# A change to a kernel

A Trainium2 kernel in raw Bass. Each change is traced through the code before it is run; then its result is given, and at the end why.

## The inputs

From the reference program:

~~~python
kernel_name = 'mk_macaron_d4_jaxref_r8_a52e1c'
~~~

The reference program's inputs, by name, type and shape:

~~~text
L0_attn_x: float32 [8, 256, 128]
L0_attn_w_qkv: float32 [128, 384]
L0_attn_w_out: float32 [128, 128]
L0_ffn_wqkv: float32 [2, 128, 1536]
L0_ffn_q_scale: float32 [2, 64]
L0_ffn_k_scale: float32 [2, 64]
L0_ffn_wo: float32 [2, 512, 128]
L0_ffn_ln_g: float32 [2, 128]
L0_ffn_ln_b: float32 [2, 128]
L0_ffn_w1: float32 [2, 128, 682]
L0_ffn_b1: float32 [2, 682]
L0_ffn_w2: float32 [2, 341, 128]
L0_ffn_b2: float32 [2, 128]
L1_attn_w_qkv: float32 [128, 384]
L1_attn_b_qkv: float32 [384]
L1_attn_w_out: float32 [128, 128]
L1_attn_b_out: float32 [128]
L1_ffn_W_fc: float32 [512, 128]
L1_ffn_W_proj: float32 [128, 512]
L2_attn_random_phases: float32 [128]
L2_attn_W_mag: float32 [128, 128]
L2_attn_b_mag: float32 [128]
L2_attn_W_q: float32 [128, 128]
L2_attn_b_q: float32 [128]
L2_attn_ln_g: float32 [512]
L2_attn_ln_b: float32 [512]
L2_attn_W1: float32 [256, 512]
L2_attn_b1: float32 [256]
L2_attn_W2: float32 [128, 256]
L2_attn_b2: float32 [128]
L2_ffn_W: float32 [128, 128]
L2_ffn_b: float32 [128]
L2_ffn_V_r: float32 [128, 32]
L2_ffn_C: float32 [128, 32]
L3_attn_gamma: float32 [128]
L3_attn_w_qkva: float32 [384, 128]
L3_ffn_ln1_g: float32 [128]
L3_ffn_ln1_b: float32 [128]
L3_ffn_ln2_g: float32 [128]
L3_ffn_ln2_b: float32 [128]
L3_ffn_mha_wq: float32 [2, 128, 16, 8]
L3_ffn_mha_bq: float32 [2, 16, 8]
L3_ffn_mha_wk: float32 [2, 128, 16, 8]
L3_ffn_mha_bk: float32 [2, 16, 8]
L3_ffn_mha_wv: float32 [2, 128, 16, 8]
L3_ffn_mha_bv: float32 [2, 16, 8]
L3_ffn_mha_wo: float32 [2, 16, 8, 128]
L3_ffn_mha_bo: float32 [2, 128]
L3_ffn_mha_rw: float32 [128, 2]
L3_ffn_mha_rb: float32 [2]
L3_ffn_ffn_rw: float32 [128, 8]
L3_ffn_ffn_rb: float32 [8]
L3_ffn_fw1: float32 [8, 128, 256]
L3_ffn_fw2: float32 [8, 256, 128]
~~~

## The kernel

This version passes the check below. Parts that the changes do not touch are left out, as marked.

~~~python
from contextlib import ExitStack
import numpy as np
import concourse.bass as bass
from concourse import mybir
F32 = mybir.dt.float32
BF16 = mybir.dt.bfloat16
U32 = mybir.dt.uint32
ALU = mybir.AluOpType
ACT = mybir.ActivationFunctionType
AXX = mybir.AxisListType.X
P = 128
BATCH, SEQ = 8, 256
TOKENS = BATCH * SEQ
CHUNK = 512
NCHUNK = TOKENS // CHUNK
PER = CHUNK // SEQ
BANK = 512
BANKS = 8
# ... lines 19 to 24 stand in the diff
HEADS, KD = 16, P // 16
M_EXPERTS, EXPERTS, TOP_K, FF = 2, 8, 2, 2 * P
RANK = 32
def packed(parts):
    at, out = 0, {}
    for name, columns in parts:
# ... lines 31 to 33 left out
COLUMNS = ([f"L0_{n}{l}_{h}" for l in range(DEPTH) for n in ("qs", "ks") for h in range(2)] + [f"L0_{n}{l}" for l in range(DEPTH) for n in ("lg", "lb", "b2")]
# ... lines 35 to 38 left out
           + ["bo0", "bo1", "partition"] + [f"{x}{a}" for a in ("L1_0", "L3_0", "L3_1") for x in "qkv"] + [ "eps5", "eps6", "eps8", "zero"])
COL = {n: i for i, n in enumerate(COLUMNS)}
ROUTE = M_EXPERTS + EXPERTS
CONST, CONST_N = packed([("ident", P), ("center", P), ("mean", P),
                         ("cos_q", SEQ), ("sin_q", SEQ), ("cos_k", SEQ), ("sin_k", SEQ),
                         ("pos", SEQ), ("headsum", 32), ("meanrow", 16), ("dft_k1", P), ("dft_k2", P), ("dft_v1", P), ("dft_v2", P),
# ... lines 45 to 47 left out
PARTS, STACKS = 3, 4
# ... lines 49 to 64 left out
        self.sem, self.base = sem, base
# ... lines 66 to 69 left out
        self.eng, self.sem, self.n = eng, sem, 0
    def did(self, inst):
        inst.then_inc(self.sem, 1)
        self.n += 1
    def wait_ge(self):
        self.eng.wait_ge(self.sem, self.n)
class Arena:
    def __init__(self, whole, columns):
        self.whole, self.columns, self.used = whole, columns, 0
    def take(self, columns, rows=P):
        at = self.used
        self.used += columns
        assert self.used <= self.columns, (self.used, self.columns)
        return self.whole[0:rows, at:at + columns]
    def take_bf16(self, columns, rows=P):
        return self.take((columns + 1) // 2, rows).bitcast(BF16)
def seqs(ap, n=PER):
    return ap.rearrange("p (b s) -> p b s", b=n)
def table(ap, n=PER):
    return ap.unsqueeze(1).to_broadcast([ap.shape[0], n, SEQ])
def chunk(c):
    return slice(c * CHUNK, (c + 1) * CHUNK)
class Kern:
    def __init__(self, nc, ctx, ins, out):
# ... lines 94 to 104 left out
        self.probs = self.sbuf("probs", [P, 16 * BATCH])
        self.arena_n = 28032 + 10 * P + P
        self.whole = self.sbuf("arena", [P, self.arena_n])
        self.ps = ctx.enter_context(nc.psum_tensor("ps", [P, BANKS, BANK], F32))
        self.scratch = nc.dram_tensor("scratch", (STACKS, 2 * (PARTS + 2), P, SEQ), BF16, kind="Internal").ap()
# ... lines 110 to 114 left out
        self.vector_step, self.scalar_step, self.pool_step = (self.sem(n) for n in ("vector_step", "scalar_step", "pool_step"))
# ... lines 116 to 132 left out
    def K(self, name):
        at, n = CONST[name]
        return self.const[:, at:at + n]
    def C(self, name):
        return self.cols[:, COL[name]:COL[name] + 1]
    def wp(self, group, name):
        at, n = W[group][name]
        return self.wt[group][:, at:at + n]
    def mm(self, o, lhsT, rhs, start=True, stop=True):
        return self.nc.tensor.matmul(o, lhsT, rhs, start=start, stop=stop, skip_group_check=True)
# ... lines 143 to 146 left out
    def sig(self, name, per):
        return self.k.flag(name, per)
    def wait_ge(self, eng, flag, n):
        if n > 0:
            eng.wait_ge(flag.sem, flag.at(n))
# ... lines 152 to 161 left out
class Norm(Stage):
    def __init__(self, k, src, dst, eps, sq, sd, scale=None, shift=None):
        super().__init__(k, "norm")
        self.src, self.dst, self.eps, self.sq, self.sd, self.scale, self.shift = src, dst, eps, sq, sd, scale, shift
        self.centered, self.squared, self.summed = self.sig("centered", NCHUNK), self.sig("squared", NCHUNK), self.sig("summed", NCHUNK)
        self.logged, self.inverted = self.sig("logged", NCHUNK), self.sig("inverted", NCHUNK)
        self.done = self.sig("done", NCHUNK)
    def sig(self, name, per):
        return self.k.flag(f"norm_{name}", per)
    def wait_done(self, eng, c):
        self.wait_ge(eng, self.done, c + 1)
    def tensor(self, eng, src_ready=None):
        k, ps = self.k, self.k.ps
        for c in range(NCHUNK + 1):
            if c < NCHUNK:
                if src_ready is not None:
                    src_ready(eng, c)
                k.mm(ps[:, 2 * c, :], k.K("center"), self.src[:, chunk(c)]).then_inc(self.centered.sem, 1)
            if c > 0:
                self.wait_ge(eng, self.squared, c)
                k.mm(ps[:, 2 * c - 1, :], k.K("mean"), self.sq[:, chunk(c - 1)]).then_inc(self.summed.sem, 1)
    def scalar(self, eng):
        k, ps, S = self.k, self.k.ps, self.k.nc.scalar
        S.preload_act_table_set("natural_log_exp_and_others")
        for c in range(NCHUNK + 1):
            if c < NCHUNK:
                self.wait_ge(eng, self.centered, c + 1)
                S.activation(self.sq[:, chunk(c)], ps[:, 2 * c, :], ACT.Square).then_inc(self.squared.sem, 1)
            if c > 0:
                sd = self.sd[:, chunk(c - 1)]
                self.wait_ge(eng, self.summed, c)
                S.activation(sd, ps[:, 2 * c - 1, :], ACT.Ln, bias=k.C(self.eps)).then_inc(self.logged.sem, 1)
                self.wait_ge(eng, self.logged, c)
                S.activation(sd, sd, ACT.Exp, scale=-0.5).then_inc(self.inverted.sem, 1)
    def vector(self, eng, ch):
        k, ps, V = self.k, self.k.ps, self.k.nc.vector
        for c in range(NCHUNK):
            self.wait_ge(eng, self.inverted, c + 1)
            d = self.dst[:, chunk(c)]
            if self.scale is None:
                h = V.tensor_tensor(d, ps[:, 2 * c, :], self.sd[:, chunk(c)], ALU.mult)
            else:
                ch.did(V.scalar_tensor_tensor(d, ps[:, 2 * c, :], k.C(self.scale), self.sd[:, chunk(c)], ALU.mult, ALU.mult))
                ch.wait_ge()
                h = V.tensor_scalar(d, d, k.C(self.shift), None, ALU.add)
# ... lines 207 to 213 left out
class L0Norm(Stage):
# ... lines 215 to 218 left out
        self.norm.tensor(eng)
    def scalar(self, eng, ch):
        self.norm.scalar(eng)
# ... lines 222 to 228 stand in the diff
        self.l, self.w = l, f"L0f{l}"
        self.H = [a.take(CHUNK) for _ in range(2)]
# ... lines 231 to 237 stand in the diff
        self.probT = [a.take(2 * SEQ).rearrange("p (j t s) -> p j t s", j=2, t=2) for _ in range(4)]
        self.oT = [a.take(4 * SEQ).rearrange("p (j s) -> p j s", j=4) for _ in range(2)]
        self.rn = [a.take(64).rearrange("p (x m) -> p x m", x=4) for _ in range(2)]
        self.mx, self.negm, self.total, self.rinv = ([a.take(8) for _ in range(2)] for _ in range(4))
# ... lines 242 to 249 stand in the diff
        self.exped, self.inverted, self.scaled, self.turned, self.turn_copied = (
            self.sig(n, 2 * G) for n in ("exped", "inverted", "scaled", "turned", "turn_copied"))
        self.summed, self.added = self.sig("summed", BATCH), self.sig("added", BATCH)
    def steps(self):
        for G in range(-4, self.GROUPS + 3):
# ... lines 255 to 257 left out
    def live(self, G):
        return 0 <= G < self.GROUPS
    def project(self, eng, c, i):
        k, n = self.k, self.BLOCKS * c + i
# ... lines 262 to 264 left out
        if i < 2:
            self.wait_ge(eng, self.v_copied, self.TILES * c - 1 + i)
        else:
            self.wait_ge(eng, self.squared, n - 1)
# ... lines 269 to 290 stand in the diff
        b, g, at = G // 2, G % 2, G // 2 % PER * SEQ
        y = self.y[b // PER % 2]
        self.wait_ge(eng, self.placed, self.BLOCKS * (b // PER) + 4)
        self.wait_ge(eng, self.normed, G + 1)
# ... lines 295 to 297 left out
        for half in range(2):
            for j in range(4):
                rows = slice(32 * j, 32 * j + 32)
# ... lines 301 to 312 stand in the diff
        if p:
            self.wait_ge(eng, self.turn_copied, q)
        else:
            self.wait_ge(eng, self.o_copied, G)
        self.wait_ge(eng, self.added, (G - 1) // 2)
        for j in range(2):
            for t in range(2):
                o = k.nc.tensor.transpose(k.ps[:, 6, (2 * j + t) * P:(2 * j + t + 1) * P], self.prob[G % 2][:, 2 * p + j, t, :], k.K("ident"))
        o.then_inc(self.turned.sem, 1)
    def weigh(self, eng, G):
# ... lines 323 to 329 stand in the diff
            for x, (t, s0, n) in enumerate(((0, 0, P), (1, 0, WINDOW), (1, WINDOW, WINDOW))):
                for j in range(2):
                    h, at = 4 * g + 2 * p + j, p * SEQ + t * P + s0
                    o = mm(k.ps[L0_DIM * j:L0_DIM * (j + 1), 6, at:at + n], va[:, x, h * L0_DIM:(h + 1) * L0_DIM], pt[:, j, t, s0:s0 + n])
        o.then_inc(self.weighed.sem, 1)
    def sum_heads(self, eng, b):
        k = self.k
        self.wait_ge(eng, self.o_copied, min(2 * b + 3, self.GROUPS))
# ... lines 338 to 340 left out
    def tensor(self, eng, ch):
        k, ps = self.k, self.k.ps
        if self.r < DEPTH:
            eng.wait_ge(k.loaded[self.w], 16)
        for G, c, r in self.steps():
            ahead = c < NCHUNK
            if self.live(G):
# ... lines 348 to 363 stand in the diff
                    o = k.nc.tensor.transpose(ps[:, 7, x * P:(x + 1) * P], self.sums[:, x * P:(x + 1) * P], k.K("ident"))
                o.then_inc(self.columned.sem, 1)
            if ahead and r == 3:
                self.spread_norms(eng, c, 0)
# ... lines 368 to 380 stand in the diff
        self.wait_ge(eng, self.normed, 2 * (PER * c + b))
        for g in range(2):
            for t in range(2):
                at, wide = g * SEQ + t * P, (2 * t + g) * P
                o = k.nc.tensor.transpose(k.ps[:, 7, at:at + P], self.sq[b][:, wide:wide + P], k.K("ident"))
        o.then_inc(self.spread.sem, 1)
    def piece(self, eng, c, r, n):
# ... lines 388 to 394 stand in the diff
        rn = self.rn[b // PER % 2]
        if p == 0:
            self.wait_ge(eng, self.topped, G + 1)
        self.wait_ge(eng, self.turned, 2 * (G - 2) + p + 1)
        for j in (2 * p, 2 * p + 1):
            for t in range(2):
                at = 2 * j + t
                o = S.activation(self.prob[G % 2][:, j, t, :], k.ps[:, j, t * P:(t + 1) * P], ACT.Exp, bias=self.negm[G % 2][:, at:at + 1],
                                 scale=rn[:, 2 * (b % PER) + t, 4 * g + j:4 * g + j + 1], accum_out=self.total[G % 2][:, at:at + 1])
        o.then_inc(self.exped.sem, 1)
# ... lines 405 to 423 stand in the diff
            if ahead and r < 2:
                self.square(eng, c, 4 * r)
                self.square(eng, c, 4 * r + 1)
# ... lines 427 to 435 stand in the diff
                self.wait_ge(eng, self.summed, b - 1)
                S.activation(self.oT[b % 2][:, 2 * g:2 * g + 2, :], ps[:, 6, :].rearrange("p (j s) -> p j s", j=2), ACT.Copy).then_inc(self.o_copied.sem, 1)
            if ahead and r < 2:
# ... lines 439 to 442 left out
    def rotate(self, eng, c, i):
        n = self.BLOCKS * c + i
        self.wait_ge(eng, self.projected, n + 1)
        self.wait_ge(eng, self.squared, n + 1)
        self.wait_ge(eng, self.placed, 2 * ((n - 3) // 2 + 1))
        x = self.k.ps[:, 4 + i % 2, :].rearrange("p (b s) -> p b s", b=PER).unsqueeze(1).to_broadcast([P, 2, PER, SEQ])
# ... lines 449 to 458 stand in the diff
        self.k.nc.vector.tensor_copy(self.probT[q % 4].rearrange("p j t s -> p (j t s)"), self.k.ps[:, 6, :]).then_inc(self.turn_copied.sem, 1)
    def invert(self, eng, ch, q):
        G, at = q // 2, q % 2 * 4
        self.wait_ge(eng, self.exped, q + 1)
        self.k.nc.vector.reciprocal(self.rinv[G % 2][:, at:at + 4], self.total[G % 2][:, at:at + 4]).then_inc(self.inverted.sem, 1)
    def shift_high(self, eng, c):
        self.wait_ge(eng, self.valued, self.TILES * (c - 1))
        dv, sv = seqs(self.H[c % 2][64:P, :]), seqs(self.k.X0[64:P, chunk(c)])
        V = self.k.nc.vector
        V.memset(dv[:, :, 0:1], 0.0)
        V.tensor_copy(dv[:, :, 1:SEQ], sv[:, :, 0:SEQ - 1]).then_inc(self.high_shifted.sem, 1)
    def vector(self, eng, ch):
        k, ps, V, l = self.k, self.k.ps, self.k.nc.vector, self.l
        self.shift_high(eng, 0)
        for x, name in enumerate("qk"):
            cos, sin = k.K(f"cos_{name}"), k.K(f"sin_{name}")
            for half in range(2):
                tab, col = self.tabs[2 * x + half], k.C(f"L0_{name}s{l}_{half}")
                V.tensor_scalar(tab[:, 0, :], cos, col, None, ALU.mult)
                t = V.tensor_scalar(tab[:, 1, :], sin, col, -1.0 if half else 1.0, ALU.mult, ALU.mult)
        ch.did(t)
        ch.wait_ge()
        for G, c, r in self.steps():
            ahead = c < NCHUNK
            if self.live(G):
                b, g = G // 2, G % 2
                rq = self.rn[b // PER % 2][:, 2 * (b % PER):2 * (b % PER) + 2, 4 * g:4 * g + 4].rearrange("p t j -> p j t")
# ... lines 486 to 490 left out
            b = self.batch_at(G)
            if b is not None:
# ... lines 493 to 504 stand in the diff
                self.norm_keys(eng, c, 0)
# ... lines 506 to 527 stand in the diff
            self.wait_ge(eng, self.spread, PER * c + b + 1)
            self.wait_ge(eng, self.placed, self.BLOCKS * (c + 1))
            sp = self.k.ps[:, 7, g * SEQ:(g + 1) * SEQ].unsqueeze(1).to_broadcast([P, 2, SEQ])
            self.k.nc.vector.tensor_tensor(kb, kb, sp, ALU.mult).then_inc(self.normed.sem, 1)
    def read_piece(self, eng, c, r, n):
# ... lines 533 to 539 stand in the diff
        y = self.y[c % 2]
        self.wait_ge(eng, self.rotated, 2 * z + 2)
        self.wait_ge(eng, self.scored, 4 * (c - 1))
        G.tensor_tensor(y[:, i, :], first[:, 0, :], second[:, 1, :], ALU.add).then_inc(self.placed.sem, 1)
        G.tensor_tensor(y[:, i + 1, :], second[:, 0, :], first[:, 1, :], ALU.add).then_inc(self.placed.sem, 1)
    def scale(self, eng, q):
        G, p = q // 2, q % 2
        pr = self.prob[G % 2][:, 2 * p:2 * p + 2].rearrange("p j t s -> p (j t) s")
        rinv = self.rinv[G % 2][:, 4 * p:4 * p + 4].unsqueeze(2).to_broadcast([P, 4, P])
        self.wait_ge(eng, self.inverted, q + 1)
# ... lines 550 to 559 stand in the diff
            if ahead and r == 3:
                self.widen(eng, c, 0)
                self.widen(eng, c, 1)
            if ahead and r < 2:
                self.place(eng, 4 * c + 2 * r)
            if self.live(G):
                self.scale(eng, 2 * G)
            if ahead and r < 2:
# ... lines 568 to 573 stand in the diff
        a = self.arena
        self.l, self.w, self.last = l, f"L0f{l}", last
        self.H2, self.N2 = a.take(TOKENS), a.take(TOKENS)
        self.norm = Norm(k, self.H2, self.N2, "eps5", a.take(TOKENS), a.take(TOKENS), f"L0_lg{l}", f"L0_lb{l}")
        self.g = [a.take(CHUNK) for _ in range(2)]
        self.hh = [a.take(3 * CHUNK) for _ in range(2)]
# ... lines 580 to 582 left out
    def tensor(self, eng, ch):
        k, ps, mm = self.k, self.k.ps, self.k.mm
# ... lines 585 to 589 left out
        for c in range(NCHUNK):
# ... lines 591 to 603 left out
            for j, (at, n) in enumerate(HID_BLOCKS):
                m = mm(ps[:, ob, :], w2[0:n, j * P:(j + 1) * P], self.hh[c % 2][0:n, j * CHUNK:(j + 1) * CHUNK], start=j == 0, stop=j == 2)
            m.then_inc(self.down.sem, 1)
    def scalar(self, eng, ch):
        k, ps, S = self.k, self.k.ps, self.k.nc.scalar
# ... lines 609 to 611 left out
        for c in range(NCHUNK):
            for j, (at, n) in enumerate(HID_BLOCKS):
# ... lines 614 to 616 left out
                S.activation(self.g[j % 2][0:n, :], ps[0:n, 2 * (j % 2) + 1, :], ACT.Gelu,
                             bias=k.C(f"L0_b1{self.l}_{3 + j}")[0:n, :]).then_inc(self.gelued.sem, 1)
    def vector(self, eng, ch):
        k, ps, V = self.k, self.k.ps, self.k.nc.vector
# ... lines 621 to 623 left out
        for c in range(NCHUNK):
            cs = chunk(c)
            self.wait_ge(eng, self.down, c - 1)
            for j, (at, n) in enumerate(HID_BLOCKS):
                self.wait_ge(eng, self.gelued, 3 * c + j + 1)
                V.scalar_tensor_tensor(self.hh[c % 2][0:n, j * CHUNK:(j + 1) * CHUNK], ps[0:n, 2 * (j % 2), :],
                                       k.C(f"L0_b1{self.l}_{j}")[0:n, :], self.g[j % 2][0:n, :], ALU.add, ALU.mult).then_inc(self.gated.sem, 1)
            self.wait_ge(eng, self.down, c + 1)
            x = V.scalar_tensor_tensor(k.X0[:, cs], ps[:, 4 + c % 2, :], k.C(f"L0_b2{self.l}"), k.X0[:, cs], ALU.add, ALU.add)
# ... lines 633 to 636 left out
class L0Scan(Stage):
# ... lines 638 to 648 left out
    def tensor(self, eng, ch):
        k, ps, mm = self.k, self.k.ps, self.k.mm
# ... lines 651 to 654 left out
        for i, (wn, dn) in enumerate((("kT", "dft_k1"), ("kT", "dft_k2"), ("vT", "dft_v1"), ("vT", "dft_v2"), ("qT", "dft_v1"), ("qT", "dft_v2"))):
            mm(ps[:, i // 4, (i % 4) * P:(i % 4 + 1) * P], k.wp("L0a", wn), k.K(dn))
        mm(ps[:, 1, 2 * P:3 * P], k.K("idft1"), k.wp("L0a", "out"))
        mm(ps[:, 1, 3 * P:4 * P], k.K("idft2"), k.wp("L0a", "out")).then_inc(self.folded.sem, 1)
# ... lines 659 to 678 left out
        k, ps, S = self.k, self.k.ps, self.k.nc.scalar
# ... lines 680 to 687 left out
    def vector(self, eng, ch):
        k, ps, V = self.k, self.k.ps, self.k.nc.vector
# ... lines 690 to 692 left out
        ch.did(V.memset(seqs(self.keep, BATCH)[:, :, 0:1], 0.0))
# ... lines 694 to 714 left out
class Spike(Stage):
    def __init__(self, k):
# ... lines 717 to 720 left out
        self.relu = [a.take(4 * CHUNK) for _ in range(2)]
        self.y, self.mem, self.u, self.acc = (a.take(TOKENS) for _ in range(4))
        self.up, self.relued, self.squared = (self.sig(n, 4 * NCHUNK) for n in ("up", "relued", "squared"))
        self.down, self.copied = self.sig("down", NCHUNK), self.sig("copied", NCHUNK)
    def tensor(self, eng, ch):
        k, ps, mm = self.k, self.k.ps, self.k.mm
# ... lines 727 to 729 left out
        for c in range(NCHUNK):
# ... lines 731 to 737 left out
            for j in range(4):
                self.wait_ge(eng, self.squared, 4 * c + j + 1)
                m = mm(ps[:, ob, :], k.wp("L1f", "projT")[:, j * P:(j + 1) * P], self.relu[c % 2][:, j * CHUNK:(j + 1) * CHUNK], start=j == 0, stop=j == 3)
            m.then_inc(self.down.sem, 1)
    def scalar(self, eng, ch):
        k, ps, S = self.k, self.k.ps, self.k.nc.scalar
        self.norm.scalar(eng)
        for c in range(NCHUNK):
            self.wait_ge(eng, self.down, c - 1)
            for j in range(4):
                r = self.relu[c % 2][:, j * CHUNK:(j + 1) * CHUNK]
# ... lines 749 to 751 left out
                S.activation(r, r, ACT.Square).then_inc(self.squared.sem, 1)
# ... lines 753 to 755 left out
        k, V = self.k, self.k.nc.vector
# ... lines 757 to 772 left out
class SmallHeads(Stage):
    PAIRS, QUADS, LAG = HEADS // 2, HEADS // 4, 25
    STACKS, ROWS = STACKS, KD * len(SLOTS)
    def __init__(self, k, name, group, tag, members, causal):
# ... lines 777 to 786 left out
        self.parts = a.take_bf16(2 * PARTS * SEQ).rearrange("p (a s) -> p a s", a=2 * PARTS)
        self.masked = a.take_bf16(2 * 3 * P).rearrange("p (e s) -> p e s", e=2)
        self.va = [a.take(2 * HEADS * 3 * (KD + 1)).rearrange("p (n d) -> p n d", n=2 * HEADS) for _ in range(3)]
# ... lines 790 to 798 left out
        self.scale = float(1.0 / np.sqrt(np.float32(KD)))
        self.n1 = P if causal else SEQ
        U, H = self.units, HEADS
        self.cleared, self.opened = self.sig("cleared", 1), self.sig("opened", 1)
        self.projected, self.biased, self.low = (self.sig(n, U) for n in ("projected", "biased", "low"))
        self.valued, self.v_copied = self.sig("valued", U), self.sig("v_copied", U)
# ... lines 805 to 832 left out
    def heads_tensor(self, eng):
        k_, ps, mm, T, U = self.k, self.k.ps, self.k.mm, self.k.nc.tensor, self.units
        for s, k, i in self.steps():
# ... lines 836 to 838 left out
            if i == 0 and self.is_unit(u):
                self.wait_ge(eng, self.biased, u)
                self.wait_ge(eng, self.v_copied, k)
# ... lines 842 to 859 left out
            if i == 5 and self.is_unit(u):
                self.wait_ge(eng, self.raw_copied, u + 1)
                self.wait_ge(eng, self.mx_copied, min(k, U))
                self.wait_ge(eng, self.v_copied, min(k, U))
# ... lines 864 to 876 left out
            if i == 9 and self.is_unit(u):
                self.wait_ge(eng, self.scaled, u + 1)
                self.wait_ge(eng, self.v_copied, min(k + 1, U))
# ... lines 880 to 885 left out
            if self.is_unit(k):
                e, q, kk = i % 2, self.q[k % self.STACKS], self.kk[k % self.STACKS]
                rows = slice(64 * e, 64 * e + self.ROWS)
# ... lines 889 to 892 left out
                for t in range(2):
                    keys = SEQ if t else self.n1
# ... lines 895 to 897 left out
            if g is not None:
# ... lines 899 to 904 left out
                for t, (st, cnt, at) in enumerate(((0, SEQ, 0), (SEQ - self.n1, self.n1, SEQ))):
                    for e in range(2):
                        rows = slice(64 * e, 64 * e + self.ROWS + PARTS)
# ... lines 908 to 910 left out
            if w is not None:
# ... lines 912 to 915 left out
                if x == 0:
                    self.wait_ge(eng, self.v_copied, u + 1)
# ... lines 918 to 926 left out
    def heads_scalar(self, eng):
        k_, ps, S = self.k, self.k.ps, self.k.nc.scalar
        for s, k, i in self.steps():
# ... lines 930 to 945 left out
            if i == 7 and self.is_unit(k):
# ... lines 947 to 951 left out
                self.values_scalar(k).then_inc(self.v_copied.sem, 1)
# ... lines 953 to 957 left out
            if g is not None:
# ... lines 959 to 961 left out
                S.activation(self.pt[g % 4][:, :, 0:both], ps[:, bank:bank + 2, 0:both], ACT.Exp, scale=self.scale).then_inc(self.exped.sem, 1)
# ... lines 963 to 968 left out
    def heads_vector(self, eng, ch):
        ps, V = self.k.ps, self.k.nc.vector
        for s, k, i in self.steps():
# ... lines 972 to 984 left out
            if i == 5 and self.is_unit(u):
                self.wait_ge(eng, self.turned, u + 1)
                rows = ps[:, 7, :].rearrange("p (a d) -> p a d", d=32)[:, :, 0:2 * (KD + 1)].rearrange("p a (j d) -> p a j d", j=2)
# ... lines 988 to 995 left out
    def heads_gpsimd(self, eng, ch):
        G, U = self.k.nc.gpsimd, self.units
        for s, k, i in self.steps():
# ... lines 999 to 1004 left out
            if i == 0 and self.is_unit(u):
                mx, parts = self.mx[u % 2], self.mx_parts[u % 2]
# ... lines 1007 to 1015 left out
                G.tensor_tensor(parts[:, :, 2, :], self.mx_rest, parts[:, :, 1, :], ALU.subtract).then_inc(self.mx_split.sem, 1)
# ... lines 1017 to 1033 left out
    def sync(self, eng):
        U = self.units
        for k in range(-2, U + 1):
# ... lines 1037 to 1044 left out
            if self.is_unit(u):
# ... lines 1046 to 1050 left out
                eng.dma_start(scratch[0:2 * PARTS].rearrange("a p s -> p a s"), self.parts).then_inc(out.sem, 16)
# ... lines 1052 to 1058 left out
                rows = scratch.rearrange("a (r e g) s -> e (a r) (g s)", g=self.PAIRS, e=2)
# ... lines 1060 to 1085 left out
class L1Attend(SmallHeads):
# ... lines 1087 to 1108 left out
    def context_scalar(self, eng, u):
        self.wait_ge(eng, self.summed, u - 1)
        self.k.nc.scalar.activation(self.ctxT[u % 2], self.k.ps[:, 7, 0:SEQ], ACT.Identity, bias=self.k.C("vL1_0")).then_inc(self.ctx_copied.sem, 1)
    def out_tensor(self, b):
        self.k.mm(self.k.ps[:, 7, 0:SEQ], self.k.wp("L1a", "wo"), self.ctxT[b % 2]).then_inc(self.summed.sem, 1)
    def out_vector(self, b):
        X = self.k.X[:, b * SEQ:(b + 1) * SEQ]
        self.k.nc.vector.scalar_tensor_tensor(X, self.k.ps[:, 7, 0:SEQ], self.k.C("L1_bo"), X, ALU.add, ALU.add).then_inc(self.added.sem, 1)
class L2Ffn(Stage):
# ... lines 1118 to 1126 left out
        k, ps, mm = self.k, self.k.ps, self.k.mm
# ... lines 1128 to 1137 left out
    def scalar(self, eng, ch):
        k, ps, S = self.k, self.k.ps, self.k.nc.scalar
# ... lines 1140 to 1144 left out
        for c in range(NCHUNK):
            self.wait_ge(eng, self.up, c + 1)
            S.activation(self.y[:, chunk(c)], ps[:, 2 * c, :], ACT.Identity, bias=self.half_b, scale=0.5).then_inc(self.copied.sem, 1)
    def vector(self, eng, ch):
        k, V = self.k, self.k.nc.vector
# ... lines 1150 to 1159 left out
class L2Attend(Stage):
    def __init__(self, k):
        super().__init__(k, "l2_attend")
        a, n = self.arena, CHUNK
        four = lambda t: t.rearrange("p (i s) -> p i s", i=4)
# ... lines 1165 to 1180 left out
        self.centred, self.squared = self.sig("centred", 4 * N), self.sig("squared", 4 * N)
        self.hidden, self.gelued = self.sig("hidden", 2 * N), self.sig("gelued", 2 * N)
    def project(self, eng, c):
        k, ps = self.k, self.k.ps
# ... lines 1185 to 1189 left out
    def tensor(self, eng, ch):
        k, ps, mm = self.k, self.k.ps, self.k.mm
# ... lines 1192 to 1200 left out
        for n in range(NCHUNK + 1):
# ... lines 1202 to 1213 left out
            self.wait_ge(eng, self.squared, 4 * (c + 1))
            self.wait_ge(eng, self.rooted, c)
# ... lines 1216 to 1238 left out
    def scalar(self, eng, ch):
        k, ps, S = self.k, self.k.ps, self.k.nc.scalar
# ... lines 1241 to 1246 left out
        for n in range(NCHUNK + 1):
            c = n - 1
            ctx = self.ctxb[c % 2]
            if n < NCHUNK:
                self.wait_ge(eng, self.projected, n + 1)
                self.wait_ge(eng, self.accumulated, n)
                S.activation(self.mag, ps[:, 0, :], ACT.Sigmoid, bias=k.C("bmag")).then_inc(self.sigmoided.sem, 1)
# ... lines 1254 to 1257 left out
            if n < NCHUNK:
                self.wait_ge(eng, self.accumulated, n + 1)
                S.activation(self.am, self.am, ACT.Sqrt, bias=k.C("eps8")).then_inc(self.am_rooted.sem, 1)
            if c >= 0:
                self.wait_ge(eng, self.summed, c)
                for i in range(4):
                    self.wait_ge(eng, self.centred, 4 * c + i + 1)
                    S.activation(self.sqb[:, i, :], ctx[:, i, :], ACT.Square).then_inc(self.squared.sem, 1)
                self.wait_ge(eng, self.summed, c + 1)
                self.wait_ge(eng, self.spread, c)
                S.activation(self.dev[0:4, :], ps[0:4, 3, 0:P], ACT.Sqrt, bias=k.C("eps5")[0:4, :], scale=0.25).then_inc(self.rooted.sem, 1)
            if n < NCHUNK:
                sines(n + 1, self.rr, self.sq, self.cq)
            if c >= 0:
                self.wait_ge(eng, self.bias_ready, 1)
                self.wait_ge(eng, self.down, c)
                for o in range(2):
                    self.wait_ge(eng, self.hidden, 2 * c + o + 1)
                    S.activation(self.hb[:, o, :], ps[:, 4 + o, :], ACT.Gelu, bias=self.bias1[:, o:o + 1]).then_inc(self.gelued.sem, 1)
    def vector(self, eng, ch):
        k, ps, V = self.k, self.k.ps, self.k.nc.vector
# ... lines 1279 to 1315 left out
        for n in range(NCHUNK + 1):
# ... lines 1317 to 1319 left out
            if live:
                self.wait_ge(eng, self.projected, n + 1)
                V.tensor_scalar(self.pq, ps[:, 1, :], k.C("bq"), None, ALU.add).then_inc(self.biased.sem, 1)
# ... lines 1323 to 1345 left out
            if c >= 0:
                self.wait_ge(eng, self.rooted, c + 1)
                V.reciprocal(self.dev[0:4, :], self.dev[0:4, :]).then_inc(self.inverted.sem, 1)
# ... lines 1349 to 1366 left out
            if c >= 0:
                self.wait_ge(eng, self.down, c + 1)
                V.scalar_tensor_tensor(self.total, ps[:, 6, :], k.C("L2_b2"), oc, ALU.add, ALU.add).then_inc(self.added.sem, 1)
# ... lines 1370 to 1380 left out
class L3Scan(Stage):
# ... lines 1382 to 1384 left out
        self.h, self.sq, self.sd = (a.take(TOKENS) for _ in range(3))
# ... lines 1386 to 1389 left out
        (self.squared, self.summed, self.rooted, self.scaled, self.projected, self.gated, self.copied, self.opened, self.held) = (self.sig(x, N) for x in (
            "squared", "summed", "rooted", "scaled", "projected", "gated", "copied", "opened", "held"))
    def tensor(self, eng, ch):
        k, ps, mm = self.k, self.k.ps, self.k.mm
        self.norm.tensor(eng)
        self.norm.wait_done(eng, 3)
        for c in range(NCHUNK):
            b = 3 * (c % 2)
            self.wait_ge(eng, self.squared, c + 1)
            self.wait_ge(eng, self.rooted, c)
            mm(ps[:, 7, :], k.K("mean"), self.sq[:, chunk(c)]).then_inc(self.summed.sem, 1)
# ... lines 1401 to 1406 left out
    def scalar(self, eng, ch):
        k, ps, S = self.k, self.k.ps, self.k.nc.scalar
        self.norm.scalar(eng)
        for c in range(NCHUNK):
            cs, b = chunk(c), 3 * (c % 2)
            self.norm.wait_done(eng, c)
            S.activation(self.sq[:, cs], self.h[:, cs], ACT.Square).then_inc(self.squared.sem, 1)
            self.wait_ge(eng, self.summed, c + 1)
            S.activation(self.sd[:, cs], ps[:, 7, :], ACT.Sqrt, scale=float(P), bias=k.C("zero")).then_inc(self.rooted.sem, 1)
# ... lines 1416 to 1418 left out
    def vector(self, eng, ch):
        k, ps, V = self.k, self.k.ps, self.k.nc.vector
# ... lines 1421 to 1424 left out
        for c in range(NCHUNK):
            cs = chunk(c)
            h, sd = self.h[:, cs], self.sd[:, cs]
            self.wait_ge(eng, self.rooted, c + 1)
# ... lines 1429 to 1444 left out
class Router:
# ... lines 1446 to 1456 left out
    def scalar(self, eng):
        self.s.wait_ge(eng, self.shifted, 1)
        self.s.k.nc.scalar.activation(self.probs, self.probs, ACT.Exp).then_inc(self.exped.sem, 1)
    def vector(self, eng, ch):
        s, k, V, e, mx = self.s, self.s.k, self.s.k.nc.vector, self.e, self.small
# ... lines 1462 to 1474 left out
        V.tensor_tensor(v, v, mx.unsqueeze(2).to_broadcast([P, BATCH, e]), ALU.subtract).then_inc(self.shifted.sem, 1)
# ... lines 1476 to 1482 left out
class L3Attend(SmallHeads):
# ... lines 1484 to 1514 left out
        k, V = self.k, self.k.nc.vector
# ... lines 1516 to 1534 left out
    def context_scalar(self, eng, u):
        self.wait_ge(eng, self.summed, u // M_EXPERTS)
        self.k.nc.scalar.activation(self.ctxT[u % M_EXPERTS], self.k.ps[:, 7, 0:SEQ], ACT.Identity, bias=self.bvp[:, u:u + 1]).then_inc(self.ctx_copied.sem, 1)
# ... lines 1538 to 1545 left out
class L3Experts(Stage):
    def __init__(self, k):
# ... lines 1548 to 1562 left out
        N = TOP_K * BATCH
        self.rows_ready = self.sig("rows_ready", 1)
        self.up, self.gelued, self.gated, self.down = (self.sig(x, N) for x in ("up", "gelued", "gated", "down"))
        self.added = self.sig("added", BATCH)
        self.arrived = [k.flag(f"expert_arrived{n}", 16) for n in range(N)]
    def tensor(self, eng, ch):
        k, ps, mm = self.k, self.k.ps, self.k.mm
# ... lines 1570 to 1572 left out
        N = TOP_K * BATCH
# ... lines 1574 to 1590 left out
    def scalar(self, eng, ch):
        k, ps, S = self.k, self.k.ps, self.k.nc.scalar
        self.norm.scalar(eng)
        self.router.scalar(eng)
        for n in range(TOP_K * BATCH):
# ... lines 1596 to 1598 left out
    def vector(self, eng, ch):
        k, ps, V = self.k, self.k.ps, self.k.nc.vector
        E, N = EXPERTS, TOP_K * BATCH
# ... lines 1602 to 1606 left out
        earlier = k.K("earlier").rearrange("p (e f) -> p e f", e=E)
        for b in range(BATCH):
# ... lines 1609 to 1623 left out
        ch.did(V.reciprocal(self.small, self.small))
        ch.wait_ge()
        ch.did(TT(pv, pv, self.small.unsqueeze(2).to_broadcast([P, BATCH, E]), ALU.mult))
        ch.wait_ge()
        pick = self.pick.rearrange("p (b e) -> p b e", e=E)
        for x in range(TOP_K):
            for what, result in ((k.K("expert_row").unsqueeze(1).to_broadcast([P, BATCH, E]), self.rowf), (pv, self.gates)):
                ch.did(V.scalar_tensor_tensor(pick, rv, float(x), what, ALU.is_equal, ALU.mult))
                ch.wait_ge()
                ch.did(V.tensor_reduce(result[:, x * BATCH:(x + 1) * BATCH], pick, AXX, ALU.add))
                ch.wait_ge()
        ch.did(V.tensor_scalar(self.rowf, self.rowf, k.C("partition"), None, ALU.add))
        ch.wait_ge()
        V.tensor_copy(self.row_no, self.rowf).then_inc(self.rows_ready.sem, 1)
        for n in range(N + 2):
            if n < N:
                b, x = n // TOP_K, n % TOP_K
                self.wait_ge(eng, self.gelued, n + 1)
                V.tensor_scalar(self.hb[n % 3], self.hb[n % 3], self.gates[:, x * BATCH + b:x * BATCH + b + 1], None, ALU.mult).then_inc(self.gated.sem, 1)
# ... lines 1643 to 1650 left out
    def gpsimd(self, eng, ch):
        G = self.k.nc.gpsimd
        self.wait_ge(eng, self.rows_ready, 1)
        for n in range(TOP_K * BATCH):
            b, x = n // TOP_K, n % TOP_K
            rows = self.row_no[:, x * BATCH + b:x * BATCH + b + 1]
            eng.indirect_dma_start(self.chosen[n], None, self.k.ins["experts"], bass.IndirectOffsetOnAxis(ap=rows, axis=0)).then_inc(self.arrived[n].sem, 16)
# ... lines 1658 to 1666 left out
def program(nc, ins, out, stages=tuple(range(12))):
    with ExitStack() as ctx:
# ... lines 1669 to 1673 left out
        with nc.Block() as block:
# ... lines 1675 to 1716 left out
            def _(eng):
# ... lines 1718 to 1721 left out
                V.tensor_copy(k.ident_b[:], k.K("ident"))
# ... lines 1723 to 1736 left out
def constants():
# ... lines 1738 to 1742 left out
    causal = np.where(j > i, MASKED, 0.0)
    c["mask_q"] = np.concatenate([causal, np.zeros((P, P)), causal], 1)
    c["mask_k"] = np.concatenate([causal.T, np.zeros((P, P)), causal.T], 1)
    key = np.arange(P)[None, :]
# ... lines 1747 to 1752 stand in the diff
    inv_freq = (f4(1.0) / f4(10000.0) ** (half / f4(L0_DIM))).astype(f4)
    t = np.arange(SEQ, dtype=f4)
    fr = (t[:, None] * inv_freq[None, :]).astype(f4)
    fr = fr.astype(np.float64)
    base = (half + f4(0.4 * L0_DIM)) / f4(1.4 * L0_DIM)
# ... lines 1758 to 1765 stand in the diff
    n = np.arange(16)
    re = np.array([np.cos(2 * np.pi * f * n / 16) for f in range(9)])
    im = np.array([-np.sin(2 * np.pi * f * n / 16) for f in range(9)])
    d = {x: np.zeros((P, P)) for x in ("dft_k1", "dft_k2", "dft_v1", "dft_v2", "idft1", "idft2")}
    for h in range(8):
        r = slice(16 * h, 16 * h + 16)
        for f in range(8):
            a, b = 8 * h + f, 64 + 8 * h + f
            d["dft_k1"][r, a], d["dft_k1"][r, b] = re[f], (re[8] if f == 0 else im[f])
            if f:
# ... lines 1776 to 1778 left out
                cr, ci = 2 * np.cos(2 * np.pi * f * n / 16) / 16, -2 * np.sin(2 * np.pi * f * n / 16) / 16
# ... lines 1780 to 1788 left out
def layout(a):
# ... lines 1790 to 1794 left out
    for l in range(DEPTH):
# ... lines 1796 to 1799 left out
        for half in range(2):
            for j, (at, n) in enumerate(HID_BLOCKS):
                v = np.zeros(P, f)
                v[:n] = a["L0_ffn_b1"][l][half * HID + at:half * HID + at + n]
                col[f"L0_b1{l}_{3 * half + j}"] = v
# ... lines 1805 to 1845 left out
    col["eps5"], col["eps6"], col["eps8"], col["zero"] = (np.full(P, e) for e in (1e-5, 1e-6, 1e-8, 0.0))
# ... lines 1847 to 1860 left out
    for n, parts in g.items():
        out[n] = np.concatenate(parts, 1)
    return {n: np.ascontiguousarray(v, dtype=f) for n, v in out.items()}
def kernel(**inputs):
# ... lines 1865 to 1872 left out
    return r.results[0]["out"].T.reshape(BATCH, SEQ, P)
~~~

## The check

Each version is built for the chip and then run in the instruction-level simulator with its race detector on. The run must end, and the outputs must be finite and agree with the reference within bounds. A version can fail by a data race, a semaphore race, a deadlock, NaN or inf, wrong values, a read of memory that it has not written, or a refusal by the build. The simulator fills memory that was never written with NaN and refuses most reads of bytes that still belong to an earlier tile.

## Change 1, to the kernel above

~~~diff
--- before.py
+++ after.py
@@ -19,6 +19,7 @@
 MASKED = -3.0e38
 DEPTH, L0_HEADS, L0_DIM, WINDOW = 2, 8, 64, 64
 INNER = L0_HEADS * L0_DIM
+NORM_UNIT = 2.0 ** 10
 HID = int(P * 4 * 2 / 3)
 HID_BLOCKS = [(i, min(P, HID - i)) for i in range(0, HID, P)]
 SPIKE_HID, SPIKE_STEPS, BETA = 4 * P, 5, 0.9
@@ -222,7 +223,7 @@
     def vector(self, eng, ch):
         self.norm.vector(eng, ch)
 class L0Attend(Stage):
-    GROUPS, BLOCKS, TILES = 2 * BATCH, 8, 6
+    GROUPS, BLOCKS, TILES = 2 * BATCH, 8, 4
     def __init__(self, k, l):
         super().__init__(k, "l0_attend")
         a = self.arena
@@ -231,7 +232,7 @@
         self.tabs = [a.take(2 * SEQ).rearrange("p (t s) -> p t s", t=2) for _ in range(4)]
         self.y = [a.take(self.BLOCKS * CHUNK).rearrange("p (i s) -> p i s", i=self.BLOCKS) for _ in range(2)]
         self.prod = [a.take(2 * CHUNK).rearrange("p (t s) -> p t s", t=2) for _ in range(3)]
-        self.sq = [a.take(CHUNK) for _ in range(4)]
+        self.sq = [a.take(CHUNK) for _ in range(self.BLOCKS)]
         self.sums = self.sq[2]
         self.va = [a.take(3 * INNER).rearrange("p (x c) -> p x c", x=3) for _ in range(3)]
         self.prob = [a.take(4 * SEQ).rearrange("p (j t s) -> p j t s", j=4, t=2) for _ in range(2)]
@@ -242,8 +243,8 @@
         C, N, G = NCHUNK, self.BLOCKS * NCHUNK, self.GROUPS
         self.low_shifted, self.high_shifted = self.sig("low_shifted", C), self.sig("high_shifted", C)
         self.projected, self.squared, self.rotated, self.placed = (self.sig(n, N) for n in ("projected", "squared", "rotated", "placed"))
-        self.norm_summed = self.sig("norm_summed", 2 * C)
-        self.norm_copied, self.columned, self.rooted, self.rn_ready = (self.sig(n, C) for n in ("norm_copied", "columned", "rooted", "rn_ready"))
+        self.norm_summed, self.norm_copied, self.columned = (self.sig(n, C) for n in ("norm_summed", "norm_copied", "columned"))
+        self.bounded, self.logged, self.rn_ready, self.mixed = (self.sig(n, k_) for n, k_ in (("bounded", C), ("logged", C), ("rn_ready", C), ("mixed", BATCH)))
         self.widened, self.spread, self.normed = self.sig("widened", BATCH), self.sig("spread", BATCH), self.sig("normed", G)
         self.valued, self.v_copied = self.sig("valued", self.TILES * C), self.sig("v_copied", self.TILES * C)
         self.scored, self.topped, self.weighed, self.o_copied = (self.sig(n, G) for n in ("scored", "topped", "weighed", "o_copied"))
@@ -269,22 +270,20 @@
             self.wait_ge(eng, self.rotated, n - 1)
         k.mm(k.ps[:, 4 + i % 2, :], k.wp(self.w, "qkv")[:, i * P:(i + 1) * P], self.H[c % 2]).then_inc(self.projected.sem, 1)
     def value(self, eng, c, m):
-        k, at = self.k, m // 3 * SEQ + m % 3 * WINDOW
+        k, at = self.k, m * P
         if m < 2:
             self.wait_ge(eng, self.squared, self.BLOCKS * c + 7 + m)
             self.wait_ge(eng, self.rotated, self.BLOCKS * c + 7 + m)
         else:
             self.wait_ge(eng, self.v_copied, self.TILES * c + m - 1)
         k.mm(k.ps[:, 4 + m % 2, :], self.H[c % 2][:, at:at + P], k.wp(self.w, "qkv")[:, 2 * INNER:3 * INNER]).then_inc(self.valued.sem, 1)
-    def norm_sums(self, eng, c, r):
+    def norm_sums(self, eng, c):
         k = self.k
-        self.wait_ge(eng, self.squared, self.BLOCKS * c + 4 * r + 4)
-        if r == 0:
-            self.wait_ge(eng, self.normed, 4 * c)
+        self.wait_ge(eng, self.squared, self.BLOCKS * (c + 1))
+        self.wait_ge(eng, self.normed, 4 * c)
         for half in range(2):
-            for g in range(2):
-                m = 2 * r + g
-                o = k.mm(k.ps[32 * m:32 * m + 32, 7, :], k.K("headsum"), self.sq[2 * g + half], start=half == 0, stop=half == 1)
+            for m in range(4):
+                o = k.mm(k.ps[32 * m:32 * m + 32, 7, :], k.K("headsum"), self.sq[2 * m + half], start=half == 0, stop=half == 1)
         o.then_inc(self.norm_summed.sem, 1)
     def score(self, eng, G):
         k, ps, mm = self.k, self.k.ps, self.k.mm
@@ -301,12 +300,15 @@
                 mm(ps[:, j, 0:P], y[rows, 2 * g + half, at:at + P], y[rows, 4 + 2 * g + half, at:at + P], start=False, stop=half == 1)
         for half in range(2):
             for w in range(2):
-                q0, k0 = at + P + w * WINDOW, at + WINDOW + w * WINDOW
+                q0 = at + P + w * WINDOW
                 for j in range(4):
                     rows = slice(32 * j, 32 * j + 32)
-                    o = mm(ps[w * WINDOW:(w + 1) * WINDOW, j, P:SEQ], y[rows, 2 * g + half, q0:q0 + WINDOW], y[rows, 4 + 2 * g + half, k0:k0 + P],
+                    o = mm(ps[w * WINDOW:(w + 1) * WINDOW, j, P:SEQ], y[rows, 2 * g + half, q0:q0 + WINDOW], self.keys(y[rows, 4 + 2 * g + half, at:at + SEQ], w),
                            start=False, stop=half == 1)
         o.then_inc(self.scored.sem, 1)
+    def keys(self, y, w):
+        parts = y.rearrange("p (x s) -> p x s", s=WINDOW)
+        return parts[:, 2:4] if w else parts[:, 2:0:-1]
     def turn(self, eng, q):
         k, G, p = self.k, q // 2, q % 2
         self.wait_ge(eng, self.scaled, q + 1)
@@ -323,7 +325,7 @@
         k, mm = self.k, self.k.mm
         b, g = G // 2, G % 2
         self.wait_ge(eng, self.turn_copied, 2 * G + 2)
-        self.wait_ge(eng, self.v_copied, 3 * b + 3)
+        self.wait_ge(eng, self.mixed, b + 1)
         va = self.va[b % 3]
         for p in range(2):
             pt = self.probT[(2 * G + p) % 4]
@@ -348,16 +350,14 @@
                 self.score(eng, G)
             if self.batch_at(G) is not None:
                 self.sum_heads(eng, self.batch_at(G))
-            if r == 1 and ahead:
-                self.norm_sums(eng, c, 0)
             if r == 2 and ahead:
-                self.norm_sums(eng, c, 1)
-            if ahead:
+                self.norm_sums(eng, c)
+            if ahead and r < 2:
                 self.piece(eng, c, r, 0)
             if self.live(G - 1):
                 self.turn(eng, 2 * G - 2)
             if ahead:
-                self.piece(eng, c, r, 1)
+                self.piece(eng, c, r, r < 2)
             if ahead and r == 2:
                 self.wait_ge(eng, self.norm_copied, c + 1)
                 for x in range(4):
@@ -368,13 +368,13 @@
             if self.live(G - 1):
                 self.turn(eng, 2 * G - 1)
             if ahead:
-                self.piece(eng, c, r, 2)
+                self.piece(eng, c, r, 2 if r < 2 else 1)
+            if ahead and r == 3:
+                self.spread_norms(eng, c, 1)
             if self.live(G - 1):
                 self.weigh(eng, G - 1)
             if ahead and r < 2:
                 self.piece(eng, c, r, 3)
-            if ahead and r == 3:
-                self.spread_norms(eng, c, 1)
     def spread_norms(self, eng, c, b):
         k = self.k
         self.wait_ge(eng, self.widened, PER * c + b + 1)
@@ -388,7 +388,7 @@
         if r < 2:
             self.project(eng, c, 4 * r + n)
         else:
-            self.value(eng, c, 3 * (r - 2) + n)
+            self.value(eng, c, 2 * (r - 2) + n)
     def exps(self, eng, G, p):
         k, S = self.k, self.k.nc.scalar
         b, g = G // 2, G % 2
@@ -405,19 +405,20 @@
     def square(self, eng, c, i):
         n = self.BLOCKS * c + i
         self.wait_ge(eng, self.projected, n + 1)
-        self.wait_ge(eng, self.norm_summed, n // 4)
+        self.wait_ge(eng, self.norm_summed, c)
         self.wait_ge(eng, self.spread, PER * c)
-        self.k.nc.scalar.activation(self.sq[i % 4], self.k.ps[:, 4 + i % 2, :], ACT.Square).then_inc(self.squared.sem, 1)
+        self.k.nc.scalar.activation(self.sq[i], self.k.ps[:, 4 + i % 2, :], ACT.Square).then_inc(self.squared.sem, 1)
     def shift_low(self, eng, c):
         self.wait_ge(eng, self.valued, self.TILES * (c - 1))
         shift_scalar(self.k.nc.scalar, self.k.X0[:, chunk(c)], self.H[c % 2], slice(0, CHUNK)).then_inc(self.low_shifted.sem, 1)
     def scalar(self, eng, ch):
         k, ps, S = self.k, self.k.ps, self.k.nc.scalar
+        S.preload_act_table_set("natural_log_exp_and_others")
         self.shift_low(eng, 0)
         for G, c, r in self.steps():
             ahead = c < NCHUNK
             if ahead and r == 2:
-                self.wait_ge(eng, self.norm_summed, 2 * c + 2)
+                self.wait_ge(eng, self.norm_summed, c + 1)
                 S.activation(self.sums, ps[:, 7, :], ACT.Copy).then_inc(self.norm_copied.sem, 1)
             if self.live(G):
                 self.exps(eng, G, 0)
@@ -427,9 +428,11 @@
             if self.live(G):
                 self.exps(eng, G, 1)
             if ahead and r == 2:
-                self.wait_ge(eng, self.columned, c + 1)
-                rows = ps[:, 7, :].rearrange("p (x m d) -> p x m d", x=4, m=4)[:, :, :, 0:4]
-                S.activation(self.rn[c % 2].rearrange("p x (m d) -> p x m d", m=4), rows, ACT.Sqrt, bias=k.C("zero")).then_inc(self.rooted.sem, 1)
+                rn = self.rn[c % 2]
+                self.wait_ge(eng, self.bounded, c + 1)
+                S.activation(rn, rn, ACT.Ln, scale=NORM_UNIT ** 2).then_inc(self.logged.sem, 1)
+                self.wait_ge(eng, self.logged, c + 1)
+                S.activation(rn, rn, ACT.Exp, scale=-0.5).then_inc(self.rn_ready.sem, 1)
             if self.live(G - 1):
                 b, g = (G - 1) // 2, (G - 1) % 2
                 self.wait_ge(eng, self.weighed, G)
@@ -449,10 +452,10 @@
         tab = self.tabs[2 * (i // 4) + i % 2].unsqueeze(2).to_broadcast([P, 2, PER, SEQ])
         self.k.nc.vector.tensor_tensor(self.prod[n % 3].rearrange("p t (b s) -> p t b s", b=PER), x, tab, ALU.mult).then_inc(self.rotated.sem, 1)
     def value_copy(self, eng, c, m):
-        b = PER * c + m // 3
+        b = PER * c + m // 2
         self.wait_ge(eng, self.valued, self.TILES * c + m + 1)
         self.wait_ge(eng, self.weighed, 2 * (b - 2))
-        self.k.nc.vector.tensor_copy(self.va[b % 3][:, m % 3, :], self.k.ps[:, 4 + m % 2, :]).then_inc(self.v_copied.sem, 1)
+        self.k.nc.vector.tensor_copy(self.va[b % 3][:, 2 * (m % 2), :], self.k.ps[:, 4 + m % 2, :]).then_inc(self.v_copied.sem, 1)
     def turn_copy(self, eng, q):
         self.wait_ge(eng, self.turned, q + 1)
         self.wait_ge(eng, self.weighed, (q - 4) // 2 + 1)
@@ -493,12 +496,16 @@
                 bs = slice(b * SEQ, (b + 1) * SEQ)
                 self.wait_ge(eng, self.summed, b + 1)
                 V.tensor_tensor(k.X0[:, bs], k.X0[:, bs], ps[:, 6, 0:SEQ], ALU.add).then_inc(self.added.sem, 1)
-            if ahead:
+            if ahead and r < 2:
                 self.read_piece(eng, c, r, 0)
             if self.live(G - 1):
                 self.turn_copy(eng, 2 * G - 2)
             if ahead:
-                self.read_piece(eng, c, r, 1)
+                self.read_piece(eng, c, r, r < 2)
+            if ahead and r == 2:
+                rows = ps[:, 7, :].rearrange("p (x m d) -> p x m d", x=4, m=4)[:, :, :, 0:4]
+                self.wait_ge(eng, self.columned, c + 1)
+                V.tensor_scalar(self.rn[c % 2].rearrange("p x (m d) -> p x m d", m=4), rows, 1e-24, None, ALU.max).then_inc(self.bounded.sem, 1)
             if self.live(G):
                 self.invert(eng, ch, 2 * G)
             if ahead and r == 3:
@@ -506,22 +513,15 @@
             if self.live(G - 1):
                 self.turn_copy(eng, 2 * G - 1)
             if ahead:
-                self.read_piece(eng, c, r, 2)
+                self.read_piece(eng, c, r, 2 if r < 2 else 1)
             if self.live(G):
                 self.invert(eng, ch, 2 * G + 1)
             if ahead and r < 2:
                 self.read_piece(eng, c, r, 3)
             if ahead and r == 3:
                 self.norm_keys(eng, c, 1)
-            if ahead and r == 2:
-                rn = self.rn[c % 2].rearrange("p x m -> p (x m)")
-                self.wait_ge(eng, self.rooted, c + 1)
-                ch.did(V.tensor_scalar(rn, rn, 1e-12, None, ALU.max))
-                ch.wait_ge()
-                V.reciprocal(rn, rn).then_inc(self.rn_ready.sem, 1)
             if r == 3 and c + 1 < NCHUNK:
                 self.shift_high(eng, c + 1)
-        self.wait_ge(eng, self.rn_ready, NCHUNK)
     def norm_keys(self, eng, c, b):
         for g in range(2):
             kb = self.y[c % 2][:, 4 + 2 * g:6 + 2 * g, b * SEQ:(b + 1) * SEQ]
@@ -533,7 +533,7 @@
         if r < 2:
             self.rotate(eng, c, 4 * r + n)
         else:
-            self.value_copy(eng, c, 3 * (r - 2) + n)
+            self.value_copy(eng, c, 2 * (r - 2) + n)
     def place(self, eng, z):
         G, c, i = self.k.nc.gpsimd, z // 4, 2 * (z % 4)
         first, second = self.prod[(2 * z) % 3], self.prod[(2 * z + 1) % 3]
@@ -550,10 +550,18 @@
         self.k.nc.gpsimd.tensor_tensor(pr, pr, rinv, ALU.mult).then_inc(self.scaled.sem, 1)
     def widen(self, eng, c, b):
         self.wait_ge(eng, self.rn_ready, c + 1)
-        self.wait_ge(eng, self.norm_summed, 2 * c + 2)
+        self.wait_ge(eng, self.norm_summed, c + 1)
         wide = self.sq[b].rearrange("p (t h d) -> p t h d", t=2, d=32)
         rk = self.rn[c % 2][:, 2 * b:2 * b + 2, 8:16].unsqueeze(3).to_broadcast([P, 2, 8, 32])
         self.k.nc.gpsimd.tensor_copy(wide, rk).then_inc(self.widened.sem, 1)
+    def mix(self, eng, ch, c, m):
+        b = PER * c + m
+        va = self.va[b % 3]
+        self.wait_ge(eng, self.v_copied, self.TILES * c + 2 * m + 2)
+        ch.did(self.k.nc.gpsimd.tensor_copy(va[0:64, 1, :], va[0:64, 2, :]))
+        ch.wait_ge()
+        self.k.nc.gpsimd.tensor_copy(va[64:P, 1, :], va[64:P, 0, :]).then_inc(self.mixed.sem, 1)
+        self.wait_ge(eng, self.mixed, b + 1)
     def gpsimd(self, eng, ch):
         for G, c, r in self.steps():
             ahead = c < NCHUNK
@@ -568,6 +576,8 @@
                 self.place(eng, 4 * c + 2 * r + 1)
             if self.live(G):
                 self.scale(eng, 2 * G + 1)
+            if ahead and r >= 2:
+                self.mix(eng, ch, c, r - 2)
 class L0Glu(Stage):
     def __init__(self, k, l, last):
         super().__init__(k, "l0_glu")
@@ -1747,6 +1757,7 @@
     first = np.where((i < key) | (i > key + WINDOW), MASKED, 0.0)
     inside = i % WINDOW
     later = np.where((key > inside + WINDOW) | (key < inside), MASKED, 0.0)
+    later = np.where(i < WINDOW, np.roll(later, WINDOW, 1), later)
     c["masks"] = np.concatenate([c.pop("mask_q"), c.pop("mask_k"), first, later], 1)
     f4 = np.float32
     half = np.arange(0, L0_DIM, 2, dtype=f4)
@@ -1758,8 +1769,8 @@
     power = (t - SEQ // 2) / f4(WINDOW // 2)
     sc = base.astype(np.float64)[None, :] ** power.astype(np.float64)[:, None]
     four = lambda a: np.concatenate([a.T] * 4, 0)
-    c["cos_q"], c["sin_q"] = four(8.0 * np.cos(fr) * sc), four(8.0 * np.sin(fr) * sc)
-    c["cos_k"], c["sin_k"] = four(np.cos(fr) / sc), four(np.sin(fr) / sc)
+    c["cos_q"], c["sin_q"] = four(8.0 * NORM_UNIT * np.cos(fr) * sc), four(8.0 * NORM_UNIT * np.sin(fr) * sc)
+    c["cos_k"], c["sin_k"] = four(NORM_UNIT * np.cos(fr) / sc), four(NORM_UNIT * np.sin(fr) / sc)
     c["pos"] = np.broadcast_to(t, (P, SEQ))
     c["headsum"] = np.where(i // 32 == np.arange(32)[None, :], 1.0, 0.0)
     c["meanrow"] = np.broadcast_to(np.eye(4).reshape(1, 16) / P, (P, 16))
~~~

### Trace

1. The hunks in order.
 - `NORM_UNIT = 2.0 ** 10` is added.
 - `TILES` goes from 6 to 4. `sq` grows from 4 to 8 tiles of 512 columns.
 - `norm_summed` goes from 2C to C. `rooted` goes; `bounded`, `logged` (C) and `mixed` (BATCH) come.
 - `value` takes tokens `m * P`, banks 4 and 5. `norm_sums` runs once per chunk into bank 7.
 - `score` uses `keys`, with blocks reversed for w=0. `weigh` waits on `mixed`.
 - The tensor order changes: two value pieces for r>=2, and `spread_norms(c,1)` before `weigh`.
 - `square` writes `sq[i]`. The scalar engine preloads a table and makes `rn` by Ln and Exp.
 - `value_copy` writes `va` slots 0 and 2. Vector makes `bounded` from bank 7; its reciprocal block and final wait go.
 - `widen` has a new count. GpSimd gains `mix`, filling `va` slot 1.
 - The `later` mask is rolled and the rotary tables scaled.

2. Space. Does the arena still fit? All takes of `L0Attend` are printed: H 1024, tabs 2048, y 8192, prod 3072, sq 4096, va 4608, prob 2048, probT 2048, oT 2048, rn 128, four pairs of 8 making 64. The sum is 29376 columns, 117504 bytes. `arena_n` is 28032+1280+128 = 29440 columns, 117760 bytes. It fits with 256 bytes to spare, if the left-out constructor hands the whole arena to the stage.

3. Signal counts. For r<2 the pieces are 0, `r < 2` = True = 1, 2, 3, so 8 projections per chunk. For r>=2 they are False = 0 and then 1, so m = 0,1 at r=2 and 2,3 at r=3: 4 values, 16 in all, which is `TILES * C`. Vector and tensor use the same expressions. `norm_summed`, `norm_copied`, `columned`, `bounded`, `logged` and `rn_ready` each rise once per chunk, at r=2. `mixed` rises at r=2 and 3, eight times. All agree with the declarations.

4. Banks 4 and 5. Value m=0 waits for squared and rotated 8c+7, hence block 6 in bank 4; m=1 waits for 8c+8. m=2 waits `v_copied` 4c+1, the copy of m=0; m=3 waits 4c+2. The next chunk's project i=0 waits 4(c+1)-1, the copy of m=2; i=1 waits 4(c+1). Every bank reader is finished before the overwrite.

5. `norm_sums`. Block i belongs to m=i//2 and half=i%2, and `self.sq[2 * m + half]` matches the old 4r+2g+half. Each m owns one 32-partition quadrant. The start matmuls of half 0 clear only their own quadrant's bits (the Trainium skill, PSUM page), so half 1 accumulates properly. Squares of chunk c+1 wait `norm_summed` c+1 and `spread` 2(c+1), later than the reads of `sq[0]`, `sq[1]` (widened) and `sq[2]` (`sums`). The copy into `sums` waits for `norm_summed`, so the headsum reads are over.

6. Bank 7. Order: sums, scalar copy (`norm_copied`), transposes (`columned`), vector max (`bounded`), Ln, Exp (`rn_ready`), widen, spread. The first spread could overwrite what vector reads; it waits `widened`, which waits `rn_ready`, which follows `bounded`. Spread 1 waits `normed` 2(2c+1), the two key multiplies of batch 0. Chunk c+1's sums wait `normed` 4(c+1). Closed.

7. `rn[c%2]` is now written first by vector at G=4c-2. The previous contents served groups up to 4c-5 in scalar `exps`. Vector's `invert` in step 4c-5 has waited for `exped` of both halves, so those reads are done. Could vector or scalar read `rn` before the Exp lands, now that the wait on `rn_ready` is gone? Vector's `norm_keys` waits `spread`, behind `widened`, behind `rn_ready`. Scalar `exps` waits `topped` for G>=4c, and vector makes that after `norm_keys`. Completion is ordered, which matters because program order alone would not protect a ScalarE read-after-write. Ln to Exp has its own wait on `logged`.

8. Key order. For w=0, `parts[:, 2:0:-1]` picks blocks 2 and 1: keys 128-191, then 64-127. For w=1 it picks blocks 2, 3: keys 128-255, as before. `np.roll(later, WINDOW, 1)` for rows below 64 puts the old columns 64-127 first, which are keys 128-191. Mask and scores match. In `weigh`, x=1 needs partitions 0-63 = tokens 128-191 and 64-127 = tokens 64-127. Slot 2 holds tokens 128-255 and slot 0 tokens 0-127, so `va[0:64, 1] <- va[0:64, 2]` and `va[64:P, 1] <- va[64:P, 0]` give exactly that. x=2 takes slot 2 for queries 192-255. Correct.

9. Is the new operand legal? The moving operand is 32 partitions with free pattern [-64,2],[1,64], 128 elements into 128 output columns. Dim 0 still steps one row and all elements lie inside y. The Trainium skill does not say whether a matmul takes a negative outer step; the slicing code of the builder is not printed. This stays a residual risk of refusal.

10. `mix` ordering. It waits `v_copied` 4c+2m+2, both tiles of batch b. Its copies stay inside a partition and inside SBUF, legal for GpSimd. The first is waited for through `ch` before the second raises `mixed`, so `mixed` b+1 covers both halves. `weigh` waits `mixed` b+1. Overwriting `va[b%3]` for b+3 waits `weighed` 2(b+1), which follows `mixed`. No overlap.

11. Deadlock at r=2, G=4c-2 (for example c=2, G=6). Scalar's norm copy waits only for tensor's `norm_sums`, whose squares ended in r<2. Tensor does turn, value 0 and the transposes; vector does turn_copy, value_copy 0 and `bounded`; scalar has issued both `exps` before waiting for it. Value copy waits `weighed` 4c-4, already 4c-3. GpSimd's `mix` stands after `scale(2G+1)`, and the vector copy of m=1 stands before `invert(2G+1)`. No cycle.

12. Deadlock at r=3, G=4c-1. Both widens stand at the head of GpSimd's step and need only r=2's Exp. Tensor: value 2, spread 0, turn, value 3, spread 1, weigh. Vector: turn_copy, value_copy 2, `norm_keys` 0, turn_copy, value_copy 3, invert, `norm_keys` 1. Spread 1 needs `norm_keys` 0, which needs only spread 0. Value copy for b=2c+1 waits `weighed` 4c-2, reached in the previous step. For c=0 the waits are not positive and are skipped. No cycle, and the move of spread 1 ahead of `weigh` is harmless.

13. Numbers. `squared` uses unscaled projections, so rn = (ss·2^20)^-0.5 = 1/(1024·norm). Both q and k carry 1024 from the tables, so it cancels for k in `norm_keys` and for q in `exps`. The clamp 1e-24 on the square equals 1e-12 on the norm, and the Ln input stays above about 1e-18. Masks of -3e38 times a smaller rn stay finite and hugely negative. The set named in the preload has exp and ln, and the passing `Norm` uses Square, Ln and Exp from it; Copy is in every set per the Trainium skill (ScalarE page). Two table evaluations cost relative errors near 1e-5.

14. Weighing. The orderings, counts, mask permutation and scaling all close. The riskiest new access is the read of `va` slot 1 in `weigh`, closed by `self.wait_ge(eng, self.mixed, b + 1)`. What remains is refusal of the negative block step or a hidden smaller arena, and a small accuracy margin. The forecast is a pass.

Verdict before the run: it passes the check (chance of passing: 80 in 100).

### Result

The version passed the check.

## Why change 1 passed

A near version failed with a data race:

~~~text
RaceCondition: Serialization hazard (Pool instruction with Q7 core 0 reading SBUF partitions 64-79 then Pool instruction with Q7 core 4 reading SBUF partitions 64-79): the earlier instruction is Pool instruction #16 and engine Pool is only synchronized with Pool instructions through #15 when the current instruction issues; two Q7 cores both reading, or both writing, the same 16 SBUF partitions at the same time can corrupt data and hang the Pool engine (seen on trn2 hardware). Make the Pool engine wait for the earlier instruction's completion before it issues the current one.
Earlier instruction:
[cut]
~~~

From that version to this one:

~~~diff
--- before.py
+++ after.py
@@ -562,4 +562,5 @@
         ch.wait_ge()
         self.k.nc.gpsimd.tensor_copy(va[64:P, 1, :], va[64:P, 0, :]).then_inc(self.mixed.sem, 1)
+        self.wait_ge(eng, self.mixed, b + 1)
     def gpsimd(self, eng, ch):
         for G, c, r in self.steps():
~~~

The riskiest place is `mix`. Its second copy, `va[64:P, 1, :]` from `va[64:P, 0, :]`, starts at partition 64. Q7 cores are counted from the operand's start partition, so core 0 handles partitions 64-79. In a Pool instruction over all 128 partitions starting at 0, core 4 handles them.

The closing `self.wait_ge(eng, self.mixed, b + 1)` makes Pool wait for that copy before issuing anything further. The near version lacked only this line. Its message names core 0, then core 4, both reading 64-79, with Pool synchronized only through #15 while the earlier instruction is #16. #16 is the second copy: it reads partitions 64-79 with core 0, and the wait added right after it removes the fault. Likely #15 is the first (covered by `ch.wait_ge()`), and the later one a full-width operation such as the next step's `widen`. The waits in `widen`, on `rn_ready` and `norm_summed`, do not wait for that copy.

The rule comes from the message: two cores must not both read the same 16 partitions at once, even with no data dependence. The Trainium skill's GPSIMD page adds that successive Pool instructions are no barrier between cores. On entry the first copy starts at 0, as do the printed full-width operations, so the core maps agree; `ch.wait_ge()` then stands before the shifted copy.

On a chip. No chip run of this version is shown, and a pass in the simulator leaves that open.

The trace in hindsight. The forecast was right, but the closing reason is incomplete: step 10 ordered the data and never asked which cores serve `va[64:P]`, nor named the wait after the `mixed` increment. Step 14 credits the tensor engine's wait in `weigh`, which does not hold back Pool.

Step 12 is false in "which needs only spread 0": `norm_keys` also waits `placed` at 8(c+1), and its vector list omits `invert(eng, ch, 2 * G)` before `norm_keys` 0. Its tensor list omits `score` and the first `turn`, which stand before value 2. The no-cycle finding survives.

The pass settles step 9's doubt for the build and simulator, and that the hidden arena suffices. Step 2 rested on the left-out constructor, step 7 on the left-out `topped` lines, and step 13's "near 1e-5" is an estimate.

To carry over. When a change adds a Pool compute instruction whose operand starts at a partition other than 0, map its Q7 cores from that start and check that Pool waits for completion between it and any neighbouring Pool instruction whose different cores touch the same 16 partitions, reads included.
